# A change to a kernel

A Trainium2 kernel in raw Bass. Each change is traced through the code before it is run; then its result is given, and at the end why.

## The inputs

From the reference program:

~~~python
kernel_name = 'mk_decoder_preln_d1_seqx_r8_1f55f2'
~~~

The reference program's inputs, by name, type and shape:

~~~text
x: float32 [4, 256, 256]
ctx_512: float32 [4, 1601, 64]
L0_attn_wq: float32 [2048, 256]
L0_attn_wk: float32 [512, 256]
L0_attn_wv: float32 [512, 256]
L0_attn_wo: float32 [256, 2048]
L0_xattn_Wq: float32 [256, 256]
L0_xattn_Wkv_expand: float32 [512, 64]
L0_xattn_Wout: float32 [256, 256]
L0_ffn_w_gate: float32 [256, 1024]
L0_ffn_w_up: float32 [256, 1024]
L0_ffn_w_down: float32 [1024, 256]
~~~

## The kernel

This version passes the check below. Parts that the changes do not touch are left out, as marked.

~~~python
from contextlib import ExitStack
import numpy as np
import concourse.bass as bass
from concourse import mybir
ALU = mybir.AluOpType
ACT = mybir.ActivationFunctionType
AX = mybir.AxisListType
F32 = mybir.dt.float32
F32R = mybir.dt.float32r
BF16 = mybir.dt.bfloat16
P = 128
B, S, D = 4, 256, 256
KT = D // P
TT = S // P
H, KV, HD = 32, 8, 64
R = H // KV
HALF = HD // 2
WIN = 32
QB = 32
NQB = S // QB
WK = QB + WIN
PAIRS = KV // 2
GROUPS = KV // 4
QG = GROUPS * R
RG = QG + GROUPS
XH, XD, L = 16, 16, 64
HG = XH * XD // P
HPT = P // XD
XU0, XU1 = 4, 8
XU = XU0 + XU1
WCHUNKS = 8
LATE = 4
WARM = 10
SWAPPED = (2, 3, 4, 5, 6)
UNITS = NQB + XU
SPLIT = (3, 4, 5, 6, 7, 8, 9)
SPLIT_ORDER = [g for g in SPLIT if g >= QG] + [g for g in SPLIT if g < QG]
EARLY_SPLIT = 2
FF = 1024
FC = FF // (4 * P)
EPS = 1e-5
MASKED = -1.0e37
LAG_T, LAG_V = 3, 4
V_BLOCKS = 16 * 2 * 2 * (P // QB)
V_SECOND = V_BLOCKS - 2 * 16
ND = 4
NPT = 4
HEAD = 3
LATE_AT = (2, 4)
LAST_FILL = (13, 15)
X_FILL = {1: 0, 3: 1, 5: 2, 7: 3, 9: 4, 12: 5}
OUT0_AT = 10
IDLE_UNITS = {13: 1, 14: 1}
IDLE = {"scores": 2, "values": 1, "transposes": 1, "gates": 1, "ranks": 3, "last": 1}
HELD_AT = 2
BANK_S, BANK_PT, BANK_O, BANKS_M = 0, 2, 4, (6, 7, 5)
NM = 3
NF = 3
NEXT_USES = [("ln1", 0), ("k0", 1), ("k1", 2), ("q0", 0), ("q1", 1), ("q2", 2), ("q3", 0), ("v0", 1), ("q4", 2), ("q5", 0),
             ("q6", 1), ("q7", 2), ("v1", 0), ("xv", 1), ("xk", 2)]
USES = [("wo0", 0), ("ln1", 1), ("v0", 1), ("wo1", 0), ("ln20", 2), ("xq0", 1), ("v1", 2), ("k0", 1), ("ln21", 0),
        ("k1", 2), ("xq1", 0), ("q0", 1), ("late", 0), ("q1", 2), ("q2", 1), ("q3", 0), ("q4", 2), ("out0", 1), ("q5", 0),
        ("out1", 1), ("q6", 2), ("q7", 0), ("xv", 2), ("ln3", 1), ("xk", 2), ("down", 1)]
FFN_USES = [f"{w}{c}{j}" for c in range(FC) for j in range(2) for w in ("gate", "up")]
ORDER = [(u, None, k) for u, k in NEXT_USES]
ORDER += [(u, b, k) for b in range(B) for u, k in USES
          if (b + 1 < B or u not in dict(NEXT_USES)) and (b or u != "v1")]
ORDER = [("v1", 0, k) if u == "late" and b == 0 else (u, b, k) for u, b, k in ORDER]
HELD = B - 2
LAST_USES = [("up10", 1), ("wo0", 0), ("wo1", 0), ("ln20", 2), ("xq0", 1), ("late", 1), ("ln21", 0), ("xq1", 0), ("spread0", 0),
             ("spread1", 2), ("out0", 2), ("out1", 2), ("ln3", 0), ("down", 1)]
ORDER = [o for o in ORDER if o[1] != B - 1 and o[:2] != ("down", HELD)]
ORDER += [(u, HELD if u == "up10" else B - 1, k) for u, k in LAST_USES]
PLACE = {(u, b): (k, sum(o[2] == k for o in ORDER[:n])) for n, (u, b, k) in enumerate(ORDER)}
FFN_ORDER = [(u, b) for b in range(B) for u in FFN_USES if not (b == HELD and u.endswith(("10", "11")))]
n = FFN_ORDER.index((FFN_USES[0], B - 1))
FFN_BANKS = [(o, i % NF) for i, o in enumerate(FFN_ORDER[:n])]
FFN_BANKS += [(("gate10", HELD), 0), (("gate11", HELD), 1), (("up11", HELD), 2)]
FFN_BANKS += [(o, i % NF) for i, o in enumerate(FFN_ORDER[n:])]
FFN_PLACE = {o: (NM + k, sum(l == k for _, l in FFN_BANKS[:i])) for i, (o, k) in enumerate(FFN_BANKS)}
def ring_use(name, b):
    return PLACE[name, b] if (name, b) in PLACE else FFN_PLACE[name, b]
def cross_heads(j):
    if j < XU0:
        return [HPT * (j // 2) + j % 2 + 2 * k for k in range(4)]
    j -= XU0
    return [HPT * (j // 4) + 4 * (j % 2) + j // 2 % 2 + 2 * k for k in range(2)]
def build(nc, x, ctxT, wqk, wv, wo, xwq, xwk, xwv, xwo, wgu, wd, trig, masks, ident, rowmask, out):
    es = ExitStack()
    with es:
        def sb(name, shape, dt=F32):
            return es.enter_context(nc.sbuf_tensor(name, shape, dt))
        def sem(name):
            return es.enter_context(nc.semaphore(name))
        with nc.sbuf_tensor("wqk_sb", [P, KT, RG - len(SPLIT), 2, P], F32) as wqk_sb:
# ... lines 96 to 99 left out
        with nc.sbuf_tensor("wq_raw", [P, KT, len(SPLIT), 2, P], F32) as wq_raw:
# ... lines 101 to 111 left out
        trig_sb = sb("trig_sb", [P, 2, S])
# ... lines 113 to 129 left out
        x3_lo = sb("x3_lo", [P, KT, S], F32R)
        rope = sb("rope", [P, 2, 2, 2, S])
        qs = sb("qs", [P, PAIRS, NQB, R, QB])
        window_o = [qs[:, :, t * NQB // TT:(t + 1) * NQB // TT].rearrange("p c u r s -> p c (u r s)")
                    .rearrange("p c (r n) -> p c r n", r=R) for t in range(TT)]
        kd = sb("kd", [P, PAIRS, 2, WIN + S])
        v_sb = sb("v_sb", [P, TT, KV * HD])
        vb = sb("vb", [P, P // QB, TT, PAIRS, HD])
        prob = sb("prob", [P, ND, 512])
        mask_f = prob[:, 0, 0:2 * WK + P]
        warm = prob[:, 1, 0:P]
        mx = sb("mx", [P, ND, 8])
        total = sb("total", [P, ND, 8])
        inv = sb("inv", [P, ND, 8])
        pT = sb("pT", [P, NPT, 512])
        swaps = dict(zip(SWAPPED, (prob[:, 1], prob[:, 2], prob[:, 3], pT[:, 0], pT[:, 1])))
        ctx_sb = sb("ctx_sb", [2 * L, S])
        k2p = [sb("k2_hi", [P, HG, S], F32R), sb("k2_lo", [P, HG, S], F32R)]
        q2p = [[t[:].rearrange("p k s -> p (k s)").rearrange("p (t g n) -> p t g n", t=TT, g=HG)
                for t in ((x3_hi, x3_lo) if b + 1 < B else k2p)] for b in range(B)]
        xs_hi, xs_lo = k2p
        v2z = sb("v2z", [P, TT, XH, 2 * XD])
        o2T = sb("o2T", [P, HG, S])
        with nc.sbuf_tensor("work", [P, 16, S], F32) as work:
# ... lines 154 to 161 left out
        part_first = xn[:].rearrange("p t d -> p (t d)").bitcast(BF16).rearrange("p (k s) -> p k s", k=4)
        part_late = work[:, 0:2, :].bitcast(BF16).rearrange("p a (b s) -> p (a b) s", b=2)
        held_bf = pT[:].rearrange("p c n -> p (c n)").bitcast(BF16).rearrange("p (k s) -> p k s", s=S)
        held_beats, held_part, held_wins = held_bf[:, 0:6, :], held_bf[:, 6:10, :], held_bf[:, 10:14, :]
        wins = o2T[:].rearrange("p g s -> p (g s)").bitcast(BF16).rearrange("p (k s) -> p k s", k=4)
        ps = es.enter_context(nc.psum_tensor("ps", [P, 8, 512], F32))
        s_ident = sem("s_ident")
        s_trig = sem("s_trig")
        s_masks = sem("s_masks")
        s_rows = sem("s_rows")
        s_warm = sem("s_warm")
        s_swap = sem("s_swap")
        s_swapped = sem("s_swapped")
        s_wk = sem("s_wk")
        s_wq = [sem(f"s_wq{k}") for k in range(QG // 2)]
        s_wv = sem("s_wv")
        s_whalf = sem("s_whalf")
        s_wsplit = sem("s_wsplit")
        s_xhi = sem("s_xhi")
# ... lines 181 to 187 left out
        s_zero = sem("s_zero")
        s_cbf = sem("s_cbf")
# ... lines 190 to 197 left out
        s_sums = sem("s_sums")
# ... lines 199 to 233 left out
        kx = nc.dram_tensor("kx", (2, P, HG * S), F32, kind="Internal").ap()
        qx = nc.dram_tensor("qx", (2, TT, P, HG * P), F32, kind="Internal").ap()
        def bank(name, b):
            k, _ = ring_use(name, b)
            return ps[:, BANKS_M[k] if k < NM else BANK_PT + k - NM, :]
        rank_banks = [ps[:, BANKS_M[k], :].rearrange("p (t n) -> p t n", t=2) for k in (0, 2)]
        def half_banks(name, b):
            return bank(name, b).rearrange("p (t n) -> p t n", t=2)
        def quarter_banks(name, b):
            return bank(name, b).rearrange("p (t n) -> p t n", t=4)
        def wait_filled(eng, name, b):
            k, n = ring_use(name, b)
            eng.wait_ge(s_filled[k], n + 1)
        def wait_drained(eng, name, b):
            k, n = ring_use(name, b)
            eng.wait_ge(s_drained[k], n + 1)
        def wait_pT(eng, u):
            k = u - UNITS * (B - 1) - NQB
            if 0 <= k < XU0:
                eng.wait_ge(s_pTv, k + 1)
            else:
                eng.wait_ge(s_pT, u + 1 - (XU0 if k >= XU0 else 0))
        def weights(g, n=1):
            if g in SPLIT:
                return wq_raw[:, :, SPLIT.index(g):SPLIT.index(g) + n]
            at = g - sum(h < g for h in SPLIT)
            return wqk_sb[:, :, at:at + n]
        def before(b):
            return b - 1 if b else None
        def filled(name, b):
            return s_filled[ring_use(name, b)[0]]
        def drained(name, b):
            return s_drained[ring_use(name, b)[0]]
        def free_ring(eng, n):
            if (n - 3) % RG < GROUPS:
                eng.wait_ge(s_kd, GROUPS * ((n - 3) // RG) + (n - 3) % RG + 1)
            else:
                eng.wait_ge(s_sums, n - 2)
# ... lines 272 to 276 left out
        def _(sp):
            def v_blocks(b, tiles=(0, TT), done=s_vb):
# ... lines 279 to 281 left out
                for j in range(P // QB):
                    for own in range(2):
                        at = (j + own) // (P // QB)
                        if first + at == TT:
                            continue
                        for e in range(2):
                            src = v_sb[j * QB:(j + 1) * QB, first:min(last, TT - at), :]
                            src = src.rearrange("p t (c e d) -> p (t c) e d", e=2, d=HD)
                            to = 64 * e + WIN * (1 - own)
                            dst = vb[to:to + QB, (j + own) % (P // QB), first + at:min(last + at, TT)]
                            sp.dma_start(dst.rearrange("p t c d -> p (t c) d"), src[:, :, e, :]).then_inc(done, 16)
            def cross_keys(n):
                wait_drained(sp, "xk", n - 2 if n > 1 else None)
                for part in range(2):
                    sp.dma_start(kx[part], k2p[part][:].bitcast(F32).rearrange("p g s -> p (g s)")).then_inc(s_kx, 16)
                sp.wait_ge(s_kx, 32 * n)
                for e in range(2):
                    for c in range(4):
                        sp.dma_start(k4[64 * e + c:64 * e + 64:4, :, e].rearrange("p i g s -> p i (g s)").bitcast(F32),
                                     kx[c // 2].rearrange("(i e d) n -> e d i n", e=2, d=XD)[e]).then_inc(s_k4, 16)
            def cross_queries(b, t):
# ... lines 303 to 307 left out
                if b == 0:
                    sp.wait_ge(s_wlo, WCHUNKS)
                elif b - 1 != HELD:
                    wait_filled(sp, "down", b - 1)
# ... lines 312 to 314 left out
            def latents(b):
                for at in (0, L):
                    sp.dma_start(ctx_sb[at:at + L, :], ctxT[b]).then_inc(s_ctx, 16)
            def load_x(b):
                return x[b].rearrange("(t p) d -> p t d", p=P)
# ... lines 320 to 322 left out
            for g in (QG, QG + 1):
                sp.dma_start(weights(g)[:, :, 0], wqk[:, :, g]).then_inc(s_wk, 16)
            sp.dma_start(trig_sb[:], trig).then_inc(s_trig, 16)
            sp.dma_start(rowmask_sb[:], rowmask).then_inc(s_rows, 16)
            for g in range(0, QG, 2):
# ... lines 328 to 376 left out
        def _(pe):
            def claim(name, b):
                k, n = ring_use(name, b)
                if n:
                    pe.wait_ge(s_drained[k], n)
            def transpose_norm(name, b, n, tiles=range(TT)):
                if 0 in tiles:
                    claim(name, b)
                o = half_banks(name, b)
                for t in tiles:
                    mm = transpose_tile(o[:, :, t * P:(t + 1) * P], t, n)
                if TT - 1 in tiles:
                    mm.then_inc(filled(name, b), 1)
            def transpose_tile(o, t, n):
                pe.wait_ge(s_xn, TT * (n - 1) + t + 1)
                for k in range(KT):
                    mm = pe.transpose(o[:, k, :], xn[:, t, k * P:(k + 1) * P], ident_sb[:])
                return mm
            def rope_group(name, b, g, halves=(0, 1)):
                if 0 in halves:
                    claim(name, b)
                o = half_banks(name, b)
                for half in halves:
                    if b is not None and g in SPLIT:
                        j = SPLIT.index(g)
                        pe.wait_ge(s_xlo, b + 1)
                        if b == 0:
                            pe.wait_ge(s_wsplit, SPLIT_ORDER.index(g) + 1)
                        for k in range(KT):
                            pe.matmul(o[:, half, :], wq_hi[:, k, j, half, :], xs_hi[:, k, :], start=(k == 0), stop=False)
                            pe.matmul(o[:, half, :], wq_lo[:, k, j, half, :], xs_hi[:, k, :],
                                      start=False, stop=False)
                        for k in range(KT):
                            mm = pe.matmul(o[:, half, :], wq_hi[:, k, j, half, :], xs_lo[:, k, :],
                                           start=False, stop=(k == KT - 1))
                        continue
                    for k in range(KT):
                        mm = pe.matmul(o[:, half, :], weights(g)[:, k, 0, half, :], xnT[:, 0, k, :],
                                       start=(k == 0), stop=(k == KT - 1))
                if 1 in halves:
                    mm.then_inc(filled(name, b), 1)
            def v_tile(name, b, t, parts=range(KT)):
                if 0 in parts:
                    claim(name, b)
                for k in parts:
                    mm = pe.matmul(bank(name, b), xnT[:, 0, k, t * P:(t + 1) * P], wv_sb[:, k, :],
                                   start=(k == 0), stop=(k == KT - 1), skip_group_check=True)
                if KT - 1 in parts:
                    mm.then_inc(filled(name, b), 1)
            def unit_scores(b, i):
                u = UNITS * b + i
                if u >= 2:
                    if i < 2:
                        pe.wait_ge(s_exp, u - 1)
                    elif i < NQB + 2:
                        pe.wait_ge(s_sub, NQB * b + i - 1)
                    else:
                        pe.wait_ge(s_exp, u - 1)
                o = ps[:, BANK_S + i % 2, :]
                if i < NQB:
                    if i == 0:
                        pe.wait_ge(s_sums, RG * (b + 1))
                        pe.wait_ge(s_kd, GROUPS * (b + 1))
                    at = 0 if i == 0 else WK
                    pe.matmul(o, ident_bf[:], mask_sb[:, at:at + WK].unsqueeze(1).broadcast_to([P, KV, WK]),
                              start=True, stop=False, skip_group_check=True)
                    for p in range(PAIRS):
                        mm = pe.matmul(o[:, p * P:(p + 1) * P], qs[:, p, i].rearrange("p r s -> p (r s)"),
                                       kd[:, p, :, i * QB:i * QB + WK], start=False, stop=(p == PAIRS - 1),
                                       skip_group_check=True)
                else:
                    j = i - NQB
                    if j == 0:
                        pe.wait_ge(s_k4, 128 * (b + 1))
                        pe.wait_ge(s_q4[0], 64 * (b + 1))
                    if b == B - 1 and XU0 <= j < XU0 + 2:
                        wait_drained(pe, f"spread{j - XU0}", b)
                    elif j == XU0:
                        pe.wait_ge(s_q4[1], 64 * (b + 1))
                    tile = 0 if j < XU0 else 1
                    heads = cross_heads(j)
                    n, g, keys = len(heads), heads[0] // HPT, (tile + 1) * P
                    pairs = [h % HPT // 4 * 2 + h % 2 for h in heads[::2]]
                    pe.matmul(o.rearrange("p (g k) -> p g k", g=n)[:, :, tile * P:keys], ident_bf[:],
                              mask_sb[:, 2 * WK:].unsqueeze(1).broadcast_to([P, n, P]), start=True, stop=False,
                              skip_group_check=True)
                    for k, pair in enumerate(pairs):
                        mm = pe.matmul(o[:, 2 * k * keys:2 * (k + 1) * keys], q4[:, tile, pair, g, :],
                                       k4[:, pair, :, g, 0:keys], start=False, stop=(2 * k + 2 == n),
                                       skip_group_check=True)
                mm.then_inc(s_score, 1)
            def ffn_banks_free(b):
                for use in (FFN_USES[:4] if b - 1 == HELD else FFN_USES)[-NF:]:
                    wait_drained(pe, use, b - 1)
# ... lines 471 to 540 left out
            def latent_values(b, n=None):
                if n:
                    pe.wait_ge(s_ctx, 32 * n)
                claim("xv", b)
                for t in range(TT):
                    mm = pe.matmul(half_banks("xv", b)[:, t, :], ctx_sb[0:L, t * P:(t + 1) * P], xwv_sb,
                                   start=True, stop=True)
                mm.then_inc(filled("xv", b), 1)
            def latent_keys(b, n=None):
                if n:
                    pe.wait_ge(s_ctx, 32 * n)
                claim("xk", b)
                for g in range(HG):
                    mm = pe.matmul(half_banks("xk", b)[:, g, :], xwk_sb[:, g * P:(g + 1) * P], ctx_sb[L:2 * L, :],
                                   start=True, stop=True)
                mm.then_inc(filled("xk", b), 1)
            def cross_norm(b, t, n):
                claim(f"ln2{t}", b)
                if t == 0:
                    pe.wait_ge(s_oT, NQB * (b + 1))
                transpose_tile(quarter_banks(f"ln2{t}", b)[:, 0:KT, :], t, n).then_inc(filled(f"ln2{t}", b), 1)
            def cross_q(b, t):
                claim(f"xq{t}", b)
                wait_drained(pe, f"ln2{t}", b)
                if b == 0 and t == 0:
                    pe.wait_ge(s_xw, 16 * 2)
                for g in range(HG):
                    for k in range(KT):
                        mm = pe.matmul(quarter_banks(f"xq{t}", b)[:, g, :], xwq_sb[:, k, g * P:(g + 1) * P],
                                       xnT[:, 1, k, t * P:(t + 1) * P], start=(k == 0), stop=(k == KT - 1))
                mm.then_inc(filled(f"xq{t}", b), 1)
            def spread_queries(b, half):
                if half == 0:
                    pe.wait_ge(s_spread, 2)
                    wait_drained(pe, "xq1", b)
                claim(f"spread{half}", b)
                o = half_banks(f"spread{half}", b)
                for k in range(2):
                    for part in range(2):
                        mm = pe.matmul(o[:, k, :].rearrange("p (g n) -> p g n", g=HG),
                                       spread[:, 2 * half + k, 1 - part:1 - part + P], q2p[b][part][:, 1],
                                       start=(part == 0), stop=(part == 1))
                mm.then_inc(filled(f"spread{half}", b), 1)
            def cross_out(b, t):
                pe.wait_ge(s_o2T, TT * b + t + 1)
                claim(f"out{t}", b)
                for g in range(HG):
                    mm = pe.matmul(half_banks(f"out{t}", b)[:, 0, :], o2T[:, g, t * P:(t + 1) * P],
                                   xwo_sb[:, g, :], start=(g == 0), stop=(g == HG - 1))
                mm.then_inc(filled(f"out{t}", b), 1)
# ... lines 591 to 638 left out
            def idle(n, bank=BANKS_M[0]):
                for _ in range(n):
                    pe.matmul(ps[:, bank, 0:S], ident_sb[:], trig_sb[:, 0, :], start=True, stop=True,
                              skip_group_check=True)
            def batch(b, more):
# ... lines 644 to 674 left out
                        v_tile("v1", b, 1)
# ... lines 676 to 700 left out
                        v_tile("v1", b, 1, (LATE_AT.index(i),))
# ... lines 702 to 733 left out
                if b == 0:
                    pe.wait_ge(s_wlo, WCHUNKS)
                pe.wait_ge(s_x3hi, b + 1)
                for c in range(1 if b == HELD else FC):
# ... lines 738 to 764 left out
            pe.wait_ge(s_wk, 16 * GROUPS)
            rope_group("k0", None, QG)
            rope_group("k1", None, QG + 1)
            for g in range(QG):
                pe.wait_ge(s_wq[g // 2], 16 if (g in SPLIT) == (g ^ 1 in SPLIT) else 32)
                rope_group(f"q{g}", None, g)
                if g == QG // 2 - 1:
                    pe.wait_ge(s_wv, 16)
                    v_tile("v0", None, 0)
            v_tile("v1", None, 1)
            pe.wait_ge(s_xkv, 16 * 2)
            latent_values(None, 1)
            latent_keys(None)
            pe.wait_ge(s_cbf, 2)
            pe.wait_ge(s_zero, 2)
            for i in range(HEAD):
                unit_scores(0, i)
            for b in range(B):
                batch(b, b + 1 < B)
        @block.vector
        def _(dve):
            def row_moments(src, which, n, t, addend=None, b=None):
                m = TT * (n - 1) + t + 1
                if addend:
                    use = f"{addend}{t}"
                    wait_filled(dve, use, b)
                    dve.tensor_tensor(src[:, t, :], half_banks(use, b)[:, 0, :], src[:, t, :], ALU.add)\
                       .then_inc(drained(use, b), 1)
                    wait_drained(dve, use, b)
                dve.bn_stats(stats[:, which, t, :], src[:, t, :]).then_inc(s_stats, 1)
                dve.wait_ge(s_stats, m)
                dve.bn_aggr(moments[:, which, t, :], stats[:, which, t, :]).then_inc(s_mom, 1)
                dve.wait_ge(s_mom, m)
                dve.tensor_scalar(vareps[:, which, t:t + 1], moments[:, which, t, 1:2], EPS, None,
                                  ALU.add).then_inc(s_var, 1)
            def normalise(src, which, n, t, prior=None):
                dve.wait_ge(s_rstd, TT * (n - 1) + t + 1)
                if prior:
                    wait_filled(dve, *prior)
                dve.tensor_scalar(xn[:, t, :], src[:, t, :], moments[:, which, t, 0:1],
                                  rstd[:, which, t:t + 1], ALU.subtract, ALU.mult).then_inc(s_xn, 1)
            def rope_group(name, b, n):
                wait_filled(dve, name, b)
                if n > 2:
                    free_ring(dve, n)
                src = half_banks(name, b)
                t = rope[:, (n - 1) % 2]
                dve.tensor_tensor(t[:, 0], src, trig_sb[:, 0:1, :].broadcast_to([P, 2, S]), ALU.mult)
                for at in (0, 64):
                    here = slice(64 - at, P - at)
                    ins = dve.tensor_tensor(t[at:at + 64, 1], src[here],
                                            trig_sb[here, 1:2, :].broadcast_to([64, 2, S]), ALU.mult)
                ins.then_inc(drained(name, b), 1)
            def rope_swapped(name, b, n):
                wait_filled(dve, name, b)
                free_ring(dve, n)
                g = int(name[1:])
                t = rope[:, (n - 1) % 2]
                dve.wait_ge(s_swap, SWAPPED.index(g) + 1)
                dve.tensor_tensor(t[:, 0], half_banks(name, b), trig_sb[:, 0:1, :].broadcast_to([P, 2, S]), ALU.mult)\
                   .then_inc(drained(name, b), 1)
                other = swaps[g].rearrange("p (c s) -> p c s", c=2)
                dve.tensor_tensor(t[:, 1], other, trig_sb[:, 1:2, :].broadcast_to([P, 2, S]), ALU.mult)\
                   .then_inc(s_swapped, 1)
            def unit_shape(i):
                return dict(g=8 if i < NQB else (4 if i - NQB < XU0 else 2))
            def unit_max(b, i):
                u = UNITS * b + i
                g = unit_shape(i)["g"]
                src = ps[:, BANK_S + i % 2, :].rearrange("p (g k) -> p g k", g=g)
                dve.wait_ge(s_score, u + 1)
                if i >= NQB:
                    dve.tensor_reduce(mx[:, i % ND, 0:g], src, AX.X, ALU.max, negate=True).then_inc(s_max, 1)
                    return
                dve.tensor_reduce(mx[:, i % ND, 0:g], src, AX.X, ALU.max).then_inc(s_max, 1)
                dve.wait_ge(s_max, u + 1)
                if u >= ND:
                    dve.wait_ge(s_tr, u - ND + 1)
                dve.tensor_tensor(prob[:, i % ND, :].rearrange("p (g k) -> p g k", g=g), src,
                                  mx[:, i % ND, 0:g].unsqueeze(2).broadcast_to([P, g, 512 // g]),
                                  ALU.subtract).then_inc(s_sub, 1)
            def unit_sum(b, i):
                u = UNITS * b + i
                g = unit_shape(i)["g"]
                dve.wait_ge(s_exp, u + 1)
                if i < NQB:
                    dve.tensor_reduce(total[:, i % ND, 0:g],
                                      prob[:, i % ND, :].rearrange("p (g k) -> p g k", g=g),
                                      AX.X, ALU.add).then_inc(s_sum, 1)
                    dve.wait_ge(s_sum, NQB * b + i + 1)
                if u >= ND:
                    dve.wait_ge(s_norm, u - ND + 1)
                dve.reciprocal(inv[:, i % ND, 0:g], total[:, i % ND, 0:g]).then_inc(s_inv, 1)
            def chunk_values(b, c, j):
                wait_filled(dve, f"up{c}{j}", b)
                wait_drained(dve, f"gate{c}{j}", b)
                h = hidden[b][c][:, 2 * j:2 * j + 2, :]
                dve.tensor_tensor(h, h, half_banks(f"up{c}{j}", b), ALU.mult)\
                   .then_inc(drained(f"up{c}{j}", b), 1)
            def compare(b, c):
                n = FC * b + c + 1
                mag, to = mags[b][c], held_beats if (b, c) == (HELD, 1) else beats
                dve.wait_ge(s_mag, 2 * n)
                dve.tensor_tensor(to[:, 0:2, :], mag[:, 0::2, :], mag[:, 1::2, :], ALU.is_ge)
                dve.tensor_tensor(to[:, 2:4, :], mag[:, 0:2, :], mag[:, 2:4, :], ALU.is_ge)
                dve.tensor_tensor(to[:, 4, :], mag[:, 0, :], mag[:, 3, :], ALU.is_ge)
                dve.tensor_tensor(to[:, 5, :], mag[:, 1, :], mag[:, 2, :], ALU.is_ge).then_inc(s_beats, 1)
            def keep(src, b, c, lanes=range(4)):
                for j in lanes:
                    op, least = ((ALU.is_ge, 2.0), (ALU.is_ge, 1.0), (ALU.is_ge, 0.0), (ALU.is_le, 1.0))[j]
                    h = hidden[b][c][:, j, :]
                    dve.scalar_tensor_tensor(h, src[j], least, h, op, ALU.mult).then_inc(s_kept, 1)
            def keep_last():
                for k in range(2):
                    dve.wait_ge(s_ranks, k + 1)
                    keep([rank_banks[j // 2][:, j % 2, :] for j in range(4)], B - 1, 1, (2 * k, 2 * k + 1))
            def pair_sums(b, c, beats, part):
                n = FC * b + c + 1
                dve.wait_ge(s_beats, n)
                b01, b23, b02, b13, b03, b12 = (beats[:, k, :] for k in range(6))
                dve.tensor_tensor(part[:, 0:2, :], beats[:, 2:4, :], beats[:, 4:6, :], ALU.add)
                dve.tensor_tensor(part[:, 2, :], b02, b12, ALU.add)
                dve.tensor_tensor(part[:, 3, :], b13, b03, ALU.add).then_inc(s_part, 1)
            def rank_sums(b, c, beats, part, wins):
                n = FC * b + c + 1
                b01, b23 = (beats[:, k, :] for k in range(2))
                dve.wait_ge(s_part, n)
                dve.tensor_tensor(wins[:, 0, :], part[:, 0, :], b01, ALU.add)
                dve.tensor_tensor(wins[:, 1, :], part[:, 1, :], b01, ALU.subtract)
                dve.tensor_tensor(wins[:, 2, :], b23, part[:, 2, :], ALU.subtract)
                dve.tensor_tensor(wins[:, 3, :], part[:, 3, :], b23, ALU.add).then_inc(s_wins, 1)
            def sparsify(b, c):
                part = part_late if b == HELD or (c and b < HELD) else part_first
                compare(b, c)
                pair_sums(b, c, beats, part)
                rank_sums(b, c, beats, part, wins)
                dve.wait_ge(s_wins, FC * b + c + 1)
                keep([wins[:, j, :] for j in range(4)], b, c)
            def unit_pT(b, i):
                u = UNITS * b + i
                dve.wait_ge(s_tr, u + 1)
                dve.wait_ge(s_av, u - NPT + 1)
                dve.tensor_copy(pT[:, i % NPT, :], ps[:, BANK_PT + i % 2, :]).then_inc(s_pTv, 1)
            def rows_rest(b):
                dve.wait_ge(s_xhi, b + 1)
                dve.tensor_tensor(xs_lo[:], xnT[:, 0], xs_hi[:].bitcast(F32), ALU.subtract).then_inc(s_xlo, 1)
            def add_out(use, at, b):
                wait_filled(dve, use, at)
                dve.tensor_tensor(rows[b], half_banks(use, at), rows[b], ALU.add)\
                   .then_inc(drained(use, at), 1)
            def queries_rest(b, t):
                dve.wait_ge(s_q2hi, TT * b + t + 1)
                if b == B - 1:
                    dve.wait_ge(s_kx, 32 * B)
                dve.scalar_tensor_tensor(q2p[b][1][:, t], quarter_banks(f"xq{t}", b)[:, 0:HG, :], XD ** -0.5,
                                         q2p[b][0][:, t].bitcast(F32), ALU.mult, ALU.subtract)\
                   .then_inc(drained(f"xq{t}", b), 1)
            def keys_rest(b):
                n = 1 if b is None else b + 2
                dve.wait_ge(s_k2hi, n)
                if n > 1:
                    dve.wait_ge(s_kx, 32 * (n - 1))
                dve.tensor_tensor(k2p[1][:], half_banks("xk", b), k2p[0][:].bitcast(F32), ALU.subtract)\
                   .then_inc(drained("xk", b), 1)
            def next_group(name, b, k):
                rope_group(name, b, RG * (b + 1) + k)
            def first_units(b, prior):
                unit_max(b, 0)
                for i in range(1, HEAD):
                    unit_max(b, i)
                    unit_sum(b, i - 1)
                    if i == 1:
                        keys_rest(prior)
            def batch(b, more):
                for i in range(HEAD, NQB + LAG_V):
                    if i < NQB:
                        unit_max(b, i)
                    if i <= NQB:
# ... lines 943 to 1002 left out
                dve.tensor_tensor(x3_lo[:], half_banks("ln3", b), x3_hi[:].bitcast(F32), ALU.subtract)\
                   .then_inc(drained("ln3", b), 1)
                if more:
                    next_group("q7", b, 10)
# ... lines 1007 to 1021 left out
            dve.memset(kd[:, :, :, 0:WIN], 0.0)
            dve.memset(v2z[:], 0.0).then_inc(s_zero, 1)
            for t in range(TT):
                dve.wait_ge((s_xfirst, s_xln)[t], 16)
# ... lines 1026 to 1028 left out
            dve.wait_ge(s_ident, 16)
            dve.tensor_copy(ident_bf[:], ident_sb[:]).then_inc(s_cbf, 1)
            dve.wait_ge(s_trig, 16)
            for g in range(GROUPS):
                rope_group(f"k{g}", None, g + 1)
            for g in range(QG):
                (rope_swapped if g in SWAPPED else rope_group)(f"q{g}", None, GROUPS + g + 1)
                if g == QG // 2:
                    dve.wait_ge(s_masks, 16)
                    dve.tensor_copy(mask_sb[:], mask_f).then_inc(s_cbf, 1)
            first_units(0, None)
            for b in range(B):
                batch(b, b + 1 < B)
        @block.gpsimd
        def _(pool):
            def inverse_root(which, n, tiles=range(TT)):
                for t in tiles:
                    pool.wait_ge(s_var, TT * (n - 1) + t + 1)
                    pool.tensor_tensor(rstd[:, which, t:t + 1], vareps[:, which, t:t + 1], power[:],
                                       ALU.pow).then_inc(s_rstd, 1)
            def rope_sums(name, b, n):
                g = int(name[1:])
                if b is None and name[0] == "q" and g in SWAPPED:
                    pool.wait_ge(s_swapped, SWAPPED.index(g) + 1)
                else:
                    wait_drained(pool, name, b)
                t = rope[:, (n - 1) % 2]
                if name[0] == "q":
                    to = qs[:, 2 * (g // R):2 * (g // R) + 2, :, g % R, :]
                    cos, sin = (t[:, k].rearrange("p c (u s) -> p c u s", s=QB) for k in (0, 1))
                else:
                    to = cos = t[:, 0]
                    sin = t[:, 1]
                pool.tensor_tensor(to, cos, sin, ALU.add).then_inc(s_sums, 1)
            def unit_norm(b, i):
                u = UNITS * b + i
                g = 8 if i < NQB else (4 if i - NQB < XU0 else 2)
                pool.wait_ge(s_inv, u + 1)
                p = prob[:, i % ND, :].rearrange("p (g k) -> p g k", g=g)
                pool.tensor_tensor(p, p, inv[:, i % ND, 0:g].unsqueeze(2).broadcast_to([P, g, 512 // g]),
                                   ALU.mult).then_inc(s_norm, 1)
            def split_weights(c):
                pool.wait_ge(s_whi, c + 1)
                pool.tensor_tensor(lo_c[c], raw[:, c, :], hi_c[c].bitcast(F32), ALU.subtract)\
                    .then_inc(s_wlo, 1)
            def rest_of_weights(n):
                pool.wait_ge(s_whalf, n + 1)
                k = SPLIT.index(SPLIT_ORDER[n])
                pool.tensor_tensor(wq_lo[:, :, k], wq_raw[:, :, k], wq_hi[:, :, k].bitcast(F32),
                                   ALU.subtract).then_inc(s_wsplit, 1)
            def next_group(b, name, k):
                rope_sums(name, b, RG * (b + 1) + k)
            def batch(b, more):
                for i in range(NQB):
                    unit_norm(b, i)
                    if b == 0 and i >= LATE:
                        split_weights(i - LATE)
                if more:
                    inverse_root(0, 3 * b + 2)
                else:
                    wait_filled(pool, "q2", HELD)
                    pool.memset(spread[:].bitcast(F32), 0.0).then_inc(s_spread, 1)
                n = 3 * b + (3 if more else 2)
                if b == 0:
                    pool.wait_ge(s_xn, TT * 2)
                    for k in range(EARLY_SPLIT):
                        rest_of_weights(k)
                    split_weights(NQB - LATE)
                inverse_root(1, n, (0,))
                if b == 0:
                    pool.wait_ge(s_xn, TT * 2 + 1)
                    for c in range(NQB - LATE + 1, WCHUNKS):
                        split_weights(c)
                    for k in range(EARLY_SPLIT, len(SPLIT) - 1):
                        rest_of_weights(k)
                inverse_root(1, n, (1,))
                if b == 0:
                    pool.wait_ge(s_xn, TT * 2 + 2)
                    rest_of_weights(len(SPLIT) - 1)
                if more:
                    next_group(b, "k0", 1)
                    next_group(b, "k1", 2)
                for i in range(XU + LAG_V):
                    if 1 <= i <= XU:
                        unit_norm(b, NQB + i - 1)
                    if i in X_FILL and more:
                        next_group(b, f"q{X_FILL[i]}", 3 + X_FILL[i])
                    if i == OUT0_AT + 1:
                        inverse_root(2, n + 1, (0,))
                if more:
                    next_group(b, "q6", 9)
                inverse_root(2, n + 1, (1,))
                if more:
                    next_group(b, "q7", 10)
            pool.memset(power[:], -0.5).then_inc(s_power, 1)
            pool.memset(vb[:, 0, 0], 0.0)
            pool.memset(k4[:, 0:2].bitcast(F32), 0.0)
            pool.wait_ge(s_power, 1)
            inverse_root(0, 1)
            pool.wait_ge(s_xn, TT)
            pool.memset(k4[:, 2:].bitcast(F32), 0.0).then_inc(s_zero, 1)
            for g in range(GROUPS):
                rope_sums(f"k{g}", None, g + 1)
# ... lines 1132 to 1136 left out
        def _(act):
            def copy_norm(name, b, which):
                wait_filled(act, name, b)
                act.activation(xnT[:, which], half_banks(name, b), ACT.Copy)\
                   .then_inc(drained(name, b), 1)
            def round_rows(b):
                act.wait_ge(s_kx, 32 * (b + 1))
                wait_drained(act, "ln1", b)
                act.activation(xs_hi[:], xnT[:, 0], ACT.Copy).then_inc(s_xhi, 1)
            def half_weights(n):
                k = SPLIT.index(SPLIT_ORDER[n])
                act.activation(wq_hi[:, :, k], wq_raw[:, :, k], ACT.Copy).then_inc(s_whalf, 1)
            def v_copy(name, b, t):
                wait_filled(act, name, b)
                act.activation(v_sb[:, t, :], bank(name, b), ACT.Copy).then_inc(drained(name, b), 1)
            def keys(G, n):
                act.wait_ge(s_sums, n)
                for e in range(2):
                    ins = act.activation(kd[:, 2 * G:2 * G + 2, e, WIN:], rope[:, (n - 1) % 2, 0], ACT.Copy,
                                         scale=rowmask_sb[:, HPT + e:HPT + e + 1])
                ins.then_inc(s_kd, 1)
            def swap_halves(name, b, g):
                wait_filled(act, name, b)
                for at in (0, 64):
                    to = swaps[g][at:at + 64, :].rearrange("p (c s) -> p c s", c=2)
                    ins = act.activation(to, half_banks(name, b)[64 - at:P - at], ACT.Copy, scale=-1.0)
                ins.then_inc(s_swap, 1)
            def cross_norm(b, t):
                wait_filled(act, f"ln2{t}", b)
                act.activation(xnT[:, 1, :, t * P:(t + 1) * P], quarter_banks(f"ln2{t}", b)[:, 0:KT, :], ACT.Copy)\
                   .then_inc(drained(f"ln2{t}", b), 1)
            def cross_queries(b, t):
                wait_filled(act, f"xq{t}", b)
                if b == B - 1:
                    act.wait_ge(s_kx, 32 * B)
                act.activation(q2p[b][0][:, t], quarter_banks(f"xq{t}", b)[:, 0:HG, :], ACT.Copy,
                               scale=XD ** -0.5).then_inc(s_q2hi, 1)
            def unit_exp(b, i):
                u = UNITS * b + i
                if i < NQB:
                    act.wait_ge(s_sub, NQB * b + i + 1)
                    act.activation(prob[:, i % ND, :], prob[:, i % ND, :], ACT.Exp, scale=HD ** -0.5)\
                       .then_inc(s_exp, 1)
                    return
                act.wait_ge(s_max, u + 1)
                act.wait_ge(s_tr, u - ND + 1)
                g = 4 if i - NQB < XU0 else 2
                k = 512 // g
                for h in range(g):
                    ins = act.activation(prob[:, i % ND, h * k:(h + 1) * k],
                                         ps[:, BANK_S + i % 2, h * k:(h + 1) * k], ACT.Exp,
                                         bias=mx[:, i % ND, h:h + 1], accum_out=total[:, i % ND, h:h + 1])
                ins.then_inc(s_exp, 1)
            def unit_pT(b, i):
                u = UNITS * b + i
                act.wait_ge(s_tr, u + 1)
                if u >= NPT:
                    act.wait_ge(s_av, u - NPT + 1)
                act.activation(pT[:, i % NPT, :], ps[:, BANK_PT + i % 2, :], ACT.Copy).then_inc(s_pT, 1)
            def unit_out(b, i):
                act.wait_ge(s_av, UNITS * b + i + 1)
                n = NQB // TT
                o = window_o[i // n][:, :, :, i % n * QB:(i % n + 1) * QB].rearrange("p (e c) r s -> p e c r s", e=2)
                act.activation(o, ps[:, BANK_O:BANK_O + 2, 0:2 * P].rearrange("p e (c r s) -> p e c r s", c=PAIRS // 2, r=R),
                               ACT.Copy).then_inc(s_oT, 1)
            def cross_outputs(b, t):
                act.wait_ge(s_av, UNITS * b + NQB + (XU0, XU)[t])
                tile = slice(t * P, (t + 1) * P)
                act.activation(o2T[:, :, tile], ps[:, BANK_O, :].rearrange("p (g s) -> p g s", g=HG)[:, :, tile],
                               ACT.Copy).then_inc(s_o2T, 1)
            def latent_keys(b):
                wait_filled(act, "xk", b)
                if b is not None:
                    act.wait_ge(s_kx, 32 * (b + 1))
                act.activation(k2p[0][:], half_banks("xk", b), ACT.Copy).then_inc(s_k2hi, 1)
            def latent_values(b):
                wait_filled(act, "xv", b)
                src = half_banks("xv", b).rearrange("p t (h e d) -> p t h e d", h=XH // 2, e=2)
                for e in range(2):
                    for t in range(TT):
                        ins = act.activation(v2z[:, t, e::2, e * XD:(e + 1) * XD], src[:, t, :, e, :], ACT.Copy)
                ins.then_inc(drained("xv", b), 1)
            def round_weights(c):
                act.wait_ge(s_wraw[c // 2], 16)
                act.activation(hi_c[c], raw[:, c, :], ACT.Copy).then_inc(s_whi, 1)
            def gate(b, c, j):
                use = f"gate{c}{j}"
                wait_filled(act, use, b)
                act.activation(hidden[b][c][:, 2 * j:2 * j + 2, :], half_banks(use, b), ACT.Silu)\
                   .then_inc(drained(use, b), 1)
            def magnitudes(b, c, j):
                wait_drained(act, f"up{c}{j}", b)
                if c:
                    act.wait_ge(s_beats, FC * b + c)
                act.activation(mags[b][c][:, 2 * j:2 * j + 2, :], hidden[b][c][:, 2 * j:2 * j + 2, :], ACT.Abs)\
                   .then_inc(s_mag, 1)
            def batch(b, more):
                for i in range(HEAD, NQB + LAG_V):
# ... lines 1235 to 1239 left out
                        for j in range(2):
                            magnitudes(HELD, 0, j)
                    if i >= LAG_V:
                        unit_out(b, i - LAG_V)
                    if i < NQB:
                        unit_exp(b, i)
                    if b == 0 and HEAD <= i < HEAD + EARLY_SPLIT:
                        half_weights(i - HEAD)
                    elif b and more and NQB <= i < NQB + 2:
                        magnitudes(b - 1, 1, i - NQB)
                if more:
                    v_copy("v0", b, 0)
                    round_rows(b)
                    if b == 0:
# ... lines 1254 to 1291 left out
                wait_filled(act, "ln3", b)
                act.activation(x3_hi[:], half_banks("ln3", b), ACT.Copy).then_inc(s_x3hi, 1)
                for c in range(1 if b == HELD else FC):
                    for j in range(2):
# ... lines 1296 to 1306 left out
            copy_norm("ln1", None, 0)
            act.wait_ge(s_rows, 16)
            for G in range(GROUPS):
                keys(G, G + 1)
            for g in SWAPPED:
                swap_halves(f"q{g}", None, g)
                if g == QG // 2 - 1:
                    v_copy("v0", None, 0)
            for c in range(WCHUNKS):
                round_weights(c)
            act.wait_ge(s_ident, 16)
            act.activation(minus_bf[:], ident_sb[:], ACT.Copy, scale=-1.0).then_inc(s_minus, 1)
            v_copy("v1", None, 1)
            act.wait_ge(s_zero, 2)
            latent_values(None)
            unit_exp(0, 0)
            latent_keys(None)
            for i in range(1, HEAD):
                unit_exp(0, i)
            for b in range(B):
                batch(b, b + 1 < B)
def constants():
    inv_freq = (1.0 / np.float32(10000.0) ** (np.arange(0, HD, 2, dtype=np.float32) / np.float32(HD)))
    angle = np.arange(S, dtype=np.float32)[:, None] * inv_freq.astype(np.float32)[None, :]
    cos, sin = np.cos(angle).T, np.sin(angle).T
    trig = np.tile(np.stack([cos, sin], axis=1), (4, 1, 1)).astype(np.float32)
    trig[P // 2:, 1] *= -1
    q, k = np.arange(QB)[:, None], np.arange(WK)[None, :]
    hidden = (k > WIN + q) | (k < q)
    first = hidden | (k < WIN)
    later = np.arange(P)[None, :] > np.arange(P)[:, None]
    masks = np.concatenate([np.tile(first, (R, 1)), np.tile(hidden, (R, 1)), later], axis=1)
    masks = np.where(masks, MASKED, 0.0).astype(np.float32)
    heads = np.arange(P)[:, None] // XD == np.arange(HPT)[None, :]
    of_pair = np.arange(P)[:, None] // QB % 2 == np.arange(2)[None, :]
    rowmask = np.concatenate([heads, of_pair], axis=1).astype(np.float32)
    return trig, masks, np.eye(P, dtype=np.float32), rowmask
def kernel(x, ctx_512, L0_attn_wq, L0_attn_wk, L0_attn_wv, L0_attn_wo, L0_xattn_Wq, L0_xattn_Wkv_expand,
# ... lines 1345 to 1371 left out
    for name, v in arrays.items():
        feeds[f"in_{name}"] = np.ascontiguousarray(v)
        args[name] = nc.dram_tensor(f"in_{name}", v.shape, F32, kind="ExternalInput").ap()
    args["out"] = nc.dram_tensor("out_0", (B, S, D), F32, kind="ExternalOutput").ap()
# ... lines 1376 to 1379 left out
~~~

## The check

Each version is built for the chip and then run in the instruction-level simulator with its race detector on. The run must end, and the outputs must be finite and agree with the reference within bounds. A version can fail by a data race, a semaphore race, a deadlock, NaN or inf, wrong values, a read of memory that it has not written, or a refusal by the build. The simulator fills memory that was never written with NaN and refuses most reads of bytes that still belong to an earlier tile.

## Change 1, to the kernel above

~~~diff
--- before.py
+++ after.py
@@ -31,7 +31,9 @@
 WCHUNKS = 8
 LATE = 4
 WARM = 10
-SWAPPED = (2, 3, 4, 5, 6)
+SWAPPED = (2, 3, 4, 5, 6, 7)
+V0_AFTER = 3
+ROUNDED = 4
 UNITS = NQB + XU
 SPLIT = (3, 4, 5, 6, 7, 8, 9)
 SPLIT_ORDER = [g for g in SPLIT if g >= QG] + [g for g in SPLIT if g < QG]
@@ -133,7 +135,7 @@
         window_o = [qs[:, :, t * NQB // TT:(t + 1) * NQB // TT].rearrange("p c u r s -> p c (u r s)")
                     .rearrange("p c (r n) -> p c r n", r=R) for t in range(TT)]
         kd = sb("kd", [P, PAIRS, 2, WIN + S])
-        v_sb = sb("v_sb", [P, TT, KV * HD])
+        v_sb = sb("v_sb", [P, TT, 2, PAIRS, HD])
         vb = sb("vb", [P, P // QB, TT, PAIRS, HD])
         prob = sb("prob", [P, ND, 512])
         mask_f = prob[:, 0, 0:2 * WK + P]
@@ -142,7 +144,6 @@
         total = sb("total", [P, ND, 8])
         inv = sb("inv", [P, ND, 8])
         pT = sb("pT", [P, NPT, 512])
-        swaps = dict(zip(SWAPPED, (prob[:, 1], prob[:, 2], prob[:, 3], pT[:, 0], pT[:, 1])))
         ctx_sb = sb("ctx_sb", [2 * L, S])
         k2p = [sb("k2_hi", [P, HG, S], F32R), sb("k2_lo", [P, HG, S], F32R)]
         q2p = [[t[:].rearrange("p k s -> p (k s)").rearrange("p (t g n) -> p t g n", t=TT, g=HG)
@@ -165,13 +166,13 @@
         held_beats, held_part, held_wins = held_bf[:, 0:6, :], held_bf[:, 6:10, :], held_bf[:, 10:14, :]
         wins = o2T[:].rearrange("p g s -> p (g s)").bitcast(BF16).rearrange("p (k s) -> p k s", k=4)
         ps = es.enter_context(nc.psum_tensor("ps", [P, 8, 512], F32))
+        swaps = {g: ps[:, n % 5, :] for n, g in enumerate(SWAPPED)}
         s_ident = sem("s_ident")
         s_trig = sem("s_trig")
         s_masks = sem("s_masks")
         s_rows = sem("s_rows")
         s_warm = sem("s_warm")
         s_swap = sem("s_swap")
-        s_swapped = sem("s_swapped")
         s_wk = sem("s_wk")
         s_wq = [sem(f"s_wq{k}") for k in range(QG // 2)]
         s_wv = sem("s_wv")
@@ -285,11 +286,11 @@
                         if first + at == TT:
                             continue
                         for e in range(2):
-                            src = v_sb[j * QB:(j + 1) * QB, first:min(last, TT - at), :]
-                            src = src.rearrange("p t (c e d) -> p (t c) e d", e=2, d=HD)
+                            src = v_sb[j * QB:(j + 1) * QB, first:min(last, TT - at), e]
                             to = 64 * e + WIN * (1 - own)
                             dst = vb[to:to + QB, (j + own) % (P // QB), first + at:min(last + at, TT)]
-                            sp.dma_start(dst.rearrange("p t c d -> p (t c) d"), src[:, :, e, :]).then_inc(done, 16)
+                            sp.dma_start(dst.rearrange("p t c d -> p t (c d)"), src.rearrange("p t c d -> p t (c d)"))\
+                              .then_inc(done, 16)
             def cross_keys(n):
                 wait_drained(sp, "xk", n - 2 if n > 1 else None)
                 for part in range(2):
@@ -768,17 +769,18 @@
             for g in range(QG):
                 pe.wait_ge(s_wq[g // 2], 16 if (g in SPLIT) == (g ^ 1 in SPLIT) else 32)
                 rope_group(f"q{g}", None, g)
-                if g == QG // 2 - 1:
+                if g == V0_AFTER:
                     pe.wait_ge(s_wv, 16)
                     v_tile("v0", None, 0)
             v_tile("v1", None, 1)
+            pe.wait_ge(s_cbf, 2)
+            pe.wait_ge(s_zero, 2)
+            unit_scores(0, 0)
+            unit_scores(0, 1)
             pe.wait_ge(s_xkv, 16 * 2)
             latent_values(None, 1)
+            unit_scores(0, 2)
             latent_keys(None)
-            pe.wait_ge(s_cbf, 2)
-            pe.wait_ge(s_zero, 2)
-            for i in range(HEAD):
-                unit_scores(0, i)
             for b in range(B):
                 batch(b, b + 1 < B)
         @block.vector
@@ -820,12 +822,11 @@
                 free_ring(dve, n)
                 g = int(name[1:])
                 t = rope[:, (n - 1) % 2]
+                dve.tensor_tensor(t[:, 0], half_banks(name, b), trig_sb[:, 0:1, :].broadcast_to([P, 2, S]), ALU.mult)
                 dve.wait_ge(s_swap, SWAPPED.index(g) + 1)
-                dve.tensor_tensor(t[:, 0], half_banks(name, b), trig_sb[:, 0:1, :].broadcast_to([P, 2, S]), ALU.mult)\
-                   .then_inc(drained(name, b), 1)
                 other = swaps[g].rearrange("p (c s) -> p c s", c=2)
                 dve.tensor_tensor(t[:, 1], other, trig_sb[:, 1:2, :].broadcast_to([P, 2, S]), ALU.mult)\
-                   .then_inc(s_swapped, 1)
+                   .then_inc(drained(name, b), 1)
             def unit_shape(i):
                 return dict(g=8 if i < NQB else (4 if i - NQB < XU0 else 2))
             def unit_max(b, i):
@@ -933,7 +934,7 @@
                 for i in range(1, HEAD):
                     unit_max(b, i)
                     unit_sum(b, i - 1)
-                    if i == 1:
+                    if i == (1 if b else HEAD - 1):
                         keys_rest(prior)
             def batch(b, more):
                 for i in range(HEAD, NQB + LAG_V):
@@ -1048,10 +1049,7 @@
                                        ALU.pow).then_inc(s_rstd, 1)
             def rope_sums(name, b, n):
                 g = int(name[1:])
-                if b is None and name[0] == "q" and g in SWAPPED:
-                    pool.wait_ge(s_swapped, SWAPPED.index(g) + 1)
-                else:
-                    wait_drained(pool, name, b)
+                wait_drained(pool, name, b)
                 t = rope[:, (n - 1) % 2]
                 if name[0] == "q":
                     to = qs[:, 2 * (g // R):2 * (g // R) + 2, :, g % R, :]
@@ -1148,7 +1146,8 @@
                 act.activation(wq_hi[:, :, k], wq_raw[:, :, k], ACT.Copy).then_inc(s_whalf, 1)
             def v_copy(name, b, t):
                 wait_filled(act, name, b)
-                act.activation(v_sb[:, t, :], bank(name, b), ACT.Copy).then_inc(drained(name, b), 1)
+                act.activation(v_sb[:, t], bank(name, b).rearrange("p (c e d) -> p e c d", e=2, d=HD), ACT.Copy)\
+                   .then_inc(drained(name, b), 1)
             def keys(G, n):
                 act.wait_ge(s_sums, n)
                 for e in range(2):
@@ -1157,6 +1156,8 @@
                 ins.then_inc(s_kd, 1)
             def swap_halves(name, b, g):
                 wait_filled(act, name, b)
+                if SWAPPED.index(g) >= 5:
+                    wait_drained(act, f"q{SWAPPED[SWAPPED.index(g) - 5]}", b)
                 for at in (0, 64):
                     to = swaps[g][at:at + 64, :].rearrange("p (c s) -> p c s", c=2)
                     ins = act.activation(to, half_banks(name, b)[64 - at:P - at], ACT.Copy, scale=-1.0)
@@ -1243,8 +1244,10 @@
                         unit_out(b, i - LAG_V)
                     if i < NQB:
                         unit_exp(b, i)
-                    if b == 0 and HEAD <= i < HEAD + EARLY_SPLIT:
-                        half_weights(i - HEAD)
+                    if b == 0 and HEAD <= i < HEAD + WCHUNKS - ROUNDED:
+                        round_weights(ROUNDED + i - HEAD)
+                    elif b == 0 and i < HEAD + WCHUNKS - ROUNDED + EARLY_SPLIT:
+                        half_weights(i - HEAD - (WCHUNKS - ROUNDED))
                     elif b and more and NQB <= i < NQB + 2:
                         magnitudes(b - 1, 1, i - NQB)
                 if more:
@@ -1310,19 +1313,19 @@
                 keys(G, G + 1)
             for g in SWAPPED:
                 swap_halves(f"q{g}", None, g)
-                if g == QG // 2 - 1:
+                if g == V0_AFTER:
                     v_copy("v0", None, 0)
-            for c in range(WCHUNKS):
+            for c in range(ROUNDED):
                 round_weights(c)
+            v_copy("v1", None, 1)
             act.wait_ge(s_ident, 16)
             act.activation(minus_bf[:], ident_sb[:], ACT.Copy, scale=-1.0).then_inc(s_minus, 1)
-            v_copy("v1", None, 1)
+            unit_exp(0, 0)
             act.wait_ge(s_zero, 2)
             latent_values(None)
-            unit_exp(0, 0)
+            unit_exp(0, 1)
             latent_keys(None)
-            for i in range(1, HEAD):
-                unit_exp(0, i)
+            unit_exp(0, 2)
             for b in range(B):
                 batch(b, b + 1 < B)
 def constants():
~~~

### Trace

1. The hunks in order.
- Constants: `SWAPPED` gains 7; `V0_AFTER = 3` and `ROUNDED = 4` are new.
- `v_sb` becomes `[P, TT, 2, PAIRS, HD]`.
- `swaps` leaves `prob`/`pT` for `ps[:, n % 5, :]`. `s_swapped` is gone.
- `v_blocks`: source slice by `e`, three-dimensional DMA.
- PE start: scores 0 and 1 precede the latents, score 2 sits between them.
- `rope_swapped`: the first multiply moves ahead of `dve.wait_ge(s_swap, ...)`; `drained` moves to the second multiply.
- `first_units`: `keys_rest` moves to i = 2 for b = 0.
- `rope_sums`: always `wait_drained`.
- `v_copy`: writes by (e, c, d).
- `swap_halves`: a drained wait from index 5.
- ACT batch 0: rounds chunks 4–7, then halves two weights.
- ACT start: reordered.

2. Swap banks. The map gives q2→0, q3→1, q4→2, q5→3, q6→4, q7→0. At the start the ring uses `BANKS_M = (6, 7, 5)`, so no swap destination is a ring bank. ACT writes fp32 to PSUM, which the Trainium skill's PSUM page allows, and it lists both reads and writes for VectorE. `t[:, 1]` takes one PSUM input (`other`) and one SBUF input (`trig_sb`), so the rule against two PSUM inputs is kept.

3. Could q7's swap overwrite bank 0 while q2's is still being read? Index 5 makes ACT wait for `drained` of `q{SWAPPED[0]}`, which is q2. Ring 2 holds k1, q2, q4, q7, xk; q2 is n = 1, so the wait is for 2. DVE posts that increment on the multiply that reads bank 0, which closes the reuse.

4. Could scores overwrite a swap bank? `unit_scores(0, 0)` waits for `s_sums >= RG * 1 = 10`. The tenth sum is q7's; Pool issues it after `wait_drained` of q7, which DVE posts after reading the swap. Earlier groups are covered the same way. Scores in banks 0 and 1, and later users of 2, 3 and 4, come behind that wait on PE.

5. Do the Pool sums still see both products? `drained` is now on the `t[:, 1]` multiply, and the `t[:, 0]` multiply precedes it on the in-order Vector queue. For q3 (ring 0: ln1, q0, q3) the wait is for 3. Claims chain the ring's fills, so another use cannot supply that count early. Removing `s_swapped` loses nothing.

6. What of the source bank in `rope_swapped`? ACT runs `wait_filled(act, name, b)` and then two activations reading `half_banks(name, b)[64 - at:P - at]`: partitions 64–127, then 0–63. DVE runs `wait_filled(dve, name, b)`, `free_ring`, and then at once reads all 128 partitions of `half_banks(name, b)`. Formerly `dve.wait_ge(s_swap, ...)` stood between, so ACT's reads had finished. Now it follows DVE's first read.

7. Does another wait order those reads? For q2, ring 2, bank 5: both engines wait for `s_filled[2] >= 2`. DVE has n = 5, and `free_ring` waits for `s_sums >= 3`, which is Pool's progress and not ACT's. ACT's index is 0, so it has no drained wait. For q5 (ring 0, bank 6) DVE's n = 8 waits for `s_sums >= 6`, covering q3 and earlier; ACT's index 3 again adds nothing. For q7 (n = 10, bank 5) ACT waits for q2's drain, long past. Nothing orders the reads for any of the six groups. The Trainium skill's PSUM page counts a ScalarE read with a VectorE read in one bank and quadrant as a collision, with wrong data for the readers. Their bytes are also identical, but neither writes, so an ordinary read/write overlap does not arise. This is a bank conflict by the hardware rule.

8. Value layout. Source columns are (c, e, d), and `rearrange("p (c e d) -> p e c d", e=2, d=HD)` gives [128, 2, 4, 64], the shape of `v_sb[:, t]`. The DMA takes `e` and yields `p t (c d)` with 256 elements, matching `vb`'s PAIRS × HD. The number of DMAs and increments is unchanged. Any reader of `v_sb` in left-out lines cannot be checked.

9. Is there a cycle at the start? PE issues scores 0 and 1, xv, score 2 (`s_sub >= 1`), xk. DVE does max 0, max 1, then sum 0 on `s_exp >= 1`; ACT's exp 0 needs only `s_sub >= 1`. ACT then takes xv, exp 1 (`s_sub >= 2`), and the xk copy. DVE does max 2 (`s_score >= 3`), sum 1 (`s_exp >= 2`), and `keys_rest` (`s_k2hi >= 1`). Every wait is met by an earlier step of another engine.

10. `keys_rest` is now after `unit_max(0, 2)`. `unit_scores(0, 4)` waits for `s_sub >= 3`, which no longer implies that bank 5 has been read. Values write `BANK_O` and the next bank, 4 and 5. Whether `unit_values` waits for xk's drain is in left-out lines, so this point carries no verdict.

11. Weight rounding. In batch 0, i = 3, 4, 5, 6 round chunks 4, 5, 6, 7; i = 7, 8 run `half_weights(0)` and `(1)`. Chunks 0–3 are rounded at the start. Pool's `split_weights(0..3)` at i = 4..7 needs `s_whi` 1..4, and chunks 4–7 follow the loop. Pool also reads `raw` for those chunks later than ACT does, so the later rounding does not extend its required lifetime. `rest_of_weights` waits on `s_whalf` with counts unchanged.

12. Weighing. Layout, counts, bank reuse and start order close. The open fault is step 6: unordered ACT and DVE reads of one PSUM bank, in all six swapped groups, met early in the start phase. The doubt is whether the check raises a conflict for two reads; if it does not, the printed lines otherwise point to a pass. The forecast is a PSUM bank conflict reported as a race, held with moderate confidence.

Verdict before the run: it fails with a data race (chance of passing: 46 in 100).

### Result

The version failed with a data race.

~~~text
PsumBankConflict: PSUM bank conflict (core 0): DVE READ(ps) and the earlier Activation READ(ps) both use PSUM bank 5, partitions 0-31, and nothing orders them: the earlier instruction is Activation instruction #7 and engine DVE is only synchronized with Activation instructions through #5.
Prior Instruction I-4753 : ACT Activation out=[dt.float32@ps_set+262144:[[4096, 64], [1, 512]]] in=[dt.float32@ps_set+2560:[[4096, 64], [1, 512]], 0, -1, 0] func=ActivationFunctionType.Copy  update:S[s_swap]++1
Current Instruction I-3191 : DVE TensorTensor wait:S[s_sums]>=3 out=[dt.float32@rope_set:[[2048, 128], [1, 512]]] in=[dt.float32@ps_set+2560:[[4096, 128], [1, 512]], dt.float32@trig_sb_set:[[512, 128], [0, 2], [1, 256]]] op=AluOpType.mult 
~~~

## Trying a fix

Step 6 found it: Activation instruction #7, q2's first `swap_halves` read of bank 5, and DVE's first `rope_swapped` multiply, waiting only for `s_sums` >= 3, are unordered. The `s_swap` wait must precede that multiply again; the one helper serves all six groups.

~~~diff
--- before.py
+++ after.py
@@ -823,6 +823,6 @@
                 g = int(name[1:])
                 t = rope[:, (n - 1) % 2]
+                dve.wait_ge(s_swap, SWAPPED.index(g) + 1)
                 dve.tensor_tensor(t[:, 0], half_banks(name, b), trig_sb[:, 0:1, :].broadcast_to([P, 2, S]), ALU.mult)
-                dve.wait_ge(s_swap, SWAPPED.index(g) + 1)
                 other = swaps[g].rearrange("p (c s) -> p c s", c=2)
                 dve.tensor_tensor(t[:, 1], other, trig_sb[:, 1:2, :].broadcast_to([P, 2, S]), ALU.mult)\
~~~

ACT increments `s_swap` on its second read of the source bank, so both reads precede either DVE multiply. The wait and its count are unchanged; ACT needs only the fill and, for q7, q2's earlier drain, so no cycle arises. The remaining risk is step 10: the later `keys_rest` may still read bank 5 when unit 0's values write it, unless a left-out wait orders them. That risk is moderate. Chance of passing: 77 in 100.

The patched version passed the check.

The run confirms that the conflict is gone; the patched version was not run on a chip. The patch cures the fault and gives up just the overlap of DVE's first multiply with ACT's swap. "q2's first `swap_halves` read" is wrong: #7 is the second (`at = 64`), which posts `s_swap`. "waiting only for `s_sums` >= 3" omits `wait_filled`. Step 10's risk rests on left-out lines; no run tested that hunk alone.

## Why change 1 failed

The rule comes from the message and from the Trainium skill's PSUM page, which counts a ScalarE read with a VectorE read in one bank and quadrant as a collision. It reports wrong data and status 1004, so on a chip the results can be wrong when the two reads overlap in time. Before the change, the `s_swap` wait stood above both multiplies of `rope_swapped`.

The trace in hindsight. The forecast before the first run was right, by the right cause. Steps 6 and 7 decided it, and they hold.

The doubt in step 12, whether the check objects to two reads, is settled: it does. The message shows q2; the same gap for the other five groups follows from the code and was not shown by a run. Step 10, resting on left-out lines, raised the later `keys_rest`. The patched version keeps that hunk and the check reported nothing there, which settles nothing about a chip. Step 8 likewise left hidden readers of `v_sb` open.

To carry over. When a semaphore wait is moved below an instruction, check whether that instruction reads a PSUM bank which the signalling engine is also reading: on this chip two reads by ScalarE and VectorE of one bank and quadrant need an order too.
